# A change to a kernel

A Trainium2 kernel in raw Bass. Each change is traced through the code before it is run; then its result is given, and at the end why.

## The inputs

The reference program's inputs, by name, type and shape:

~~~text
L0_attn_a_x: float32 [1, 1024, 256]
L0_attn_a_wq: float32 [256, 16, 128]
L0_attn_a_wk: float32 [256, 16, 128]
L0_attn_a_wv: float32 [256, 16, 128]
L0_attn_a_wo: float32 [16, 128, 256]
L0_attn_a_q_scale: float32 [128]
L0_attn_a_k_scale: float32 [128]
L0_attn_b_w_attn: float32 [256, 768]
L0_attn_b_b_attn: float32 [768]
L0_attn_b_w_proj: float32 [256, 256]
L0_attn_b_b_proj: float32 [256]
L0_ffn_gate_w: float32 [16, 256]
L0_ffn_w1: float32 [16, 176, 256]
L0_ffn_w2: float32 [16, 256, 176]
L0_ffn_w3: float32 [16, 176, 256]
L0_ffn_sw1: float32 [352, 256]
L0_ffn_sw2: float32 [256, 352]
L0_ffn_sw3: float32 [352, 256]
~~~

## The kernel

This version passes the check below. Parts that the changes do not touch are left out, as marked.

~~~python
from contextlib import ExitStack
import numpy as np
import concourse.bass as bass
from concourse import mybir
F32 = mybir.dt.float32
F32R = mybir.dt.float32r
BF16 = mybir.dt.bfloat16
I32 = mybir.dt.int32
ALU = mybir.AluOpType
ACT = mybir.ActivationFunctionType
AX = mybir.AxisListType
ds = bass.ds
P = 128
N = 1024
E = 256
NT = N // P
NE = E // P
# ... lines 18 to 23 stand in the diff
LN_EPS = 1e-5
RMS_EPS = 1e-6
MASKED = -1e30
class Chain:
    def __init__(self, eng, sem):
        self.eng, self.sem, self.base, self.n = eng, sem, 0, 0
    def begin(self, base):
        self.base, self.n = base, 0
    def __call__(self, ins):
        ins.then_inc(self.sem, 1)
        self.n += 1
        self.eng.wait_ge(self.sem, self.base + self.n)
def after(eng, sem, value):
    if isinstance(value, int) and value <= 0:
        return
    eng.wait_ge(sem, value)
def own_slot(eng, met):
# ... lines 41 to 50 stand in the diff
    rstd = mk.sb("rstd", [P, NT])
    xn = mk.sb("xn", [P, NT, E]) if xn is None else xn
    xps = [mk.ps(f"xps{u}", [P, 2, 2 * P]) for u in range(NT // 2)]
    x_in = [mk.sem(f"x_in{u}") for u in range(2)]
    half_set = mk.sem("half_set")
    var_ready = mk.sem("var_ready")
    rstd_ready = mk.sem("rstd_ready")
    xn_ready = mk.sem("xn_ready")
    transposed = mk.sem("transposed")
    hi_ready = mk.sem("hi_ready")
    lo_ready = mk.sem("lo_ready")
    chain_sem = mk.sem("chain")
    with nc.Block() as block:
        if load is not None or "sync" in more:
            @block.sync
            def _(sp):
                if load is not None:
                    for u in range(2):
                        sp.dma_start(m.x[:, 4 * u:4 * u + 4, :], load[:, 4 * u:4 * u + 4, :]).then_inc(x_in[u], 16)
# ... lines 70 to 72 left out
        def _(pool):
# ... lines 74 to 76 left out
            nc.gpsimd.tensor_tensor(rstd[:], veps[:], minus_half[:], ALU.pow).then_inc(rstd_ready, 1)
            if "pool" in more:
                more["pool"](pool)
# ... lines 80 to 92 stand in the diff
            for t in range(NT):
                nc.vector.tensor_scalar(xn[:, t, :], m.x[:, t, :], mv[:, t, 0:1], rstd[:, t:t + 1],
                                        ALU.subtract, ALU.mult).then_inc(xn_ready, 1)
            for u in range(NT // 2):
                dve.wait_ge(hi_ready, u + 1)
                cols = slice(2 * P * u, 2 * P * (u + 1))
                nc.vector.tensor_tensor(m.xnt_lo[:, :, cols], xps[u][:, :, :], f32(m.xnt_hi[:, :, cols]),
                                        ALU.subtract).then_inc(lo_ready, 1)
# ... lines 101 to 103 left out
        def _(pe):
            for u in range(NT // 2):
                pe.wait_ge(xn_ready, 2 * u + 2)
                for e in range(NE):
                    for j in range(2):
# ... lines 109 to 114 stand in the diff
                more["scalar_first"](act)
            for u in range(NT // 2):
                act.wait_ge(transposed, u + 1)
                cols = slice(2 * P * u, 2 * P * (u + 1))
                if split_f32:
                    nc.scalar.activation(m.xnt[:, :, cols], xps[u][:, :, :], ACT.Copy)
                nc.scalar.activation(m.xnt_hi[:, :, cols], xps[u][:, :, :], ACT.Copy).then_inc(hi_ready, 1)
            if "scalar" in more:
                more["scalar"](act)
def three(nc, out, w_hi, w_lo, x_hi, x_lo, start, stop, **kw):
# ... lines 125 to 131 stand in the diff
    w_raw = [sb(f"w_raw{i}", [P, NE, C3]) for i in range(2)]
    w_hi = sb("w_hi", [P, NE, C3], F32R)
    w_lo = sb("w_lo", [P, NE, C3], F32R)
    wo_raw = sb("wo_raw", [P, HA, E])
    wo_hi = sb("wo_hi", [P, E], F32R)
    wo_lo = sb("wo_lo", [P, E], F32R)
    scales = sb("scales", [P, 2])
    w_in = [sem(f"w_in{i}") for i in range(2)]
    const_in = sem("const_in")
    first_hi = sem("first_hi")
    w_split = sem("w_split")
    def load_first(sp):
        sp.dma_start(w_raw[0][:, :, :], w_qkv[0]).then_inc(w_in[0], 16)
        sp.dma_start(w_raw[1][:, :, :], w_qkv[1]).then_inc(w_in[1], 16)
# ... lines 146 to 151 stand in the diff
    def first_low(pool):
        pool.wait_ge(first_hi, 1)
        nc.gpsimd.tensor_tensor(w_lo[:, :, :], w_raw[0][:, :, :], f32(w_hi[:, :, :]), ALU.subtract).then_inc(w_split, 1)
    with ExitStack() as inner:
        layer_norm(nc, inner, "ln0", m, load=x,
                   more={"sync": load_first, "scalar_first": first_high, "pool": first_low})
# ... lines 158 to 180 left out
    met = sem("met")
# ... lines 182 to 200 left out
    o_lo_out = sem("o_lo_out")
    op_mm = sem("op_mm")
    op_out = sem("op_out")
# ... lines 204 to 210 stand in the diff
            head(c, c, True)
        with eng.Fori(1, PAIRS - 1) as i:
            for c in range(2):
# ... lines 214 to 216 left out
    def bank_of(p, i):
        return pv_ps if isinstance(p, int) and p == 0 and i % 2 else mm_ps
    with nc.Block() as block:
        @block.sync
# ... lines 221 to 234 stand in the diff
                pool.wait_ge(w_in[c], (h // 2 if isinstance(h, int) else h[0]) * 16 + 16)
                after(pool, qkv_mm, (h if isinstance(h, int) else h[1]) * 8)
                own_slot(pool, met)
                nc.gpsimd.tensor_copy(w_hi[:, :, :], w_raw[c][:, :, :]).then_inc(pool_chain.sem, 1)
                pool_chain.n += 1
                pool.wait_ge(pool_chain.sem, pool_chain.base + pool_chain.n)
                nc.gpsimd.tensor_tensor(w_lo[:, :, :], w_raw[c][:, :, :], f32(w_hi[:, :, :]),
                                        ALU.subtract).then_inc(w_split, 1)
            pool_chain = Chain(pool, half_set)
            def prep_batch(p, b):
                tiles = slice(4 * b, 4 * b + 4)
# ... lines 246 to 250 left out
                qk = qkv[:, tiles, 0:2 * DA].rearrange("p t (c d) -> p t c d", d=DA)
                nc.gpsimd.tensor_tensor(qk, qk, rrms[:, tiles, :].unsqueeze(3).broadcast_to([P, 4, 2, DA]),
                                        ALU.mult).then_inc(qk_scaled, 1)
            def prep_v(p, c):
                pool.wait_ge(v_hi_out, p + 1)
                nc.gpsimd.tensor_tensor(v_lo[c][:, :, :], qkv[:, :, 2 * DA:C3], f32(v_hi[c][:, :, :]),
                                        ALU.subtract).then_inc(v_lo_out, 1)
            nc.gpsimd.memset(zeros[:, :], 0.0).then_inc(zeros_set, 1)
            nc.gpsimd.memset(minus_half[:], -0.5).then_inc(half_set, 1)
            pool_chain.n = 1
            pool.wait_ge(half_set, 1)
            prep_batch(0, 0)
# ... lines 263 to 269 stand in the diff
                own_slot(pool, met)
                nc.gpsimd.tensor_copy(wo_hi[:, :], wo_raw[:, ds(h, 1), :].rearrange("p a e -> p (a e)"))\
                    .then_inc(half_set, 1)
                pool_chain.n += 1
                pool.wait_ge(half_set, pool_chain.base + pool_chain.n)
                own_slot(pool, met)
                nc.gpsimd.tensor_tensor(wo_lo[:, :], wo_raw[:, ds(h, 1), :].rearrange("p a e -> p (a e)"),
                                        f32(wo_hi[:, :]), ALU.subtract).then_inc(wo_split, 1)
# ... lines 278 to 300 left out
        def _(act):
# ... lines 302 to 340 left out
            def head(h, par, prep):
                static = isinstance(h, int)
                for t in range(NT):
# ... lines 344 to 356 left out
                        j = (t // 2 + 2) % 4
                        o_out(h * 4 + (t // 2 - 2), j)
                    if prep and t in (3, 5):
# ... lines 360 to 366 stand in the diff
                qk_out(0, 0, b)
            v_out(0, 0)
            exp_of(0, 0, 0, 0)
# ... lines 370 to 374 left out
        def _(dve):
            chain = Chain(dve, chain_sem)
# ... lines 377 to 384 left out
            def mean_squares(p, b):
                tiles = slice(4 * b, 4 * b + 4)
# ... lines 387 to 454 left out
            base = chain.n
            each_head(dve, head)
            pt_out(8 * HA - 1, NT - 1)
            o_out(4 * HA - 2, 2)
            o_out(4 * HA - 1, 3)
# ... lines 460 to 465 stand in the diff
                if i == 0:
                    pe.wait_ge(w_split, p + 1)
                    after(pe, op_out, (p - 2) * 4)
# ... lines 469 to 473 left out
                for e in range(NE):
                    rows = slice(i * P, (i + 1) * P)
# ... lines 476 to 489 left out
            def scores(g, t, c):
                after(pe, s_exp, g - 1)
                for half in range(2):
                    cols = slice(512 * half, 512 * (half + 1))
                    rows = slice(t * P, (t + 1) * P)
# ... lines 495 to 520 left out
            def project(h, j):
# ... lines 522 to 525 left out
                for k in range(2):
                    rows = slice((2 * j + k) * P, (2 * j + k + 1) * P)
# ... lines 528 to 571 left out
            for j in range(4):
                project(HA - 1, j)
def mixture(nc, scope, tag, m, w13, w2a, w2b, shared, more=(), store=None):
    more = dict(more)
    mk = m.inner(scope, tag)
# ... lines 577 to 584 stand in the diff
            more["sync"](sp)
        for c in range(4):
            es = slice(4 * c, 4 * c + 4)
            sp.dma_start(w13_sb[:, es, :, :], w13[:, es]).then_inc(w_in, 16)
        sp.dma_start(w2_sb[:, :, 0, :], w2a).then_inc(w_in, 16)
        sp.wait_ge(w2_zero, 1)
# ... lines 591 to 633 stand in the diff
    b_ht, b_ht_out, b_y, b_y_out = sem("b_ht"), sem("b_ht_out"), sem("b_y"), sem("b_y_out")
    b_stored = [sem(f"b_stored{i}") for i in range(2)]
    a_mm, b_mm, silu_out, h_out, h_t = sem("a_mm"), sem("b_mm"), sem("silu_out"), sem("h_out"), sem("h_t")
    h_hi_out, h_lo_out, y_mm, y_out = sem("h_hi_out"), sem("h_lo_out"), sem("y_mm"), sem("y_out")
    x_out, stored, chain_sem = sem("x_out"), sem("stored"), sem("chain")
    EARLY = 5
    def bc(ap):
        return ap.unsqueeze(2).broadcast_to(G)
    def steps_of_blocks(eng, step):
        fours = (BLOCKS - 5) // 4
        step(1, 1)
        step(2, 2)
        with eng.Fori(0, fours) as i:
            for k in range(3, 7):
                step(i * 4 + k, k % 4)
        for b in range(3 + 4 * fours, BLOCKS - 2):
            step(b, b % 4)
    with nc.Block() as block:
# ... lines 652 to 677 stand in the diff
                    sp.dma_start(store[:, t, :], m.x[:, t, :]).then_inc(stored, 16)
                sp.wait_ge(stored, 16 * NT)
        @block.gpsimd
        def _(pool):
# ... lines 682 to 712 stand in the diff
                act.wait_ge(a_mm, t + 1)
                after(act, h_out, t - 1)
# ... lines 715 to 717 left out
                nc.scalar.activation(ht_hi[t % 2][:, :, :].rearrange("p a b -> p (a b)"), h_ps[0][:, 0:3 * P],
                                     ACT.Copy).then_inc(h_hi_out, 1)
# ... lines 720 to 723 left out
            def xt_out(b, c):
                c %= 2
                act.wait_ge(b_xt, b + 1)
# ... lines 727 to 747 left out
            def step(b, c):
                silu(b + 1, (c + 1) % 4)
                xt_out(b + 2, (c + 2) % 4)
                y_of(b - 1, (c + 3) % 4)
# ... lines 752 to 758 left out
                shared_tile(t)
        @block.vector
# ... lines 761 to 813 stand in the diff
                dve.wait_ge(b_mm, t + 1)
                after(dve, h_t, t - 1)
                V.tensor_tensor(hidden[q][:, 0:F], gated[q][:, :], u_ps[1][:, 0:F], ALU.mult).then_inc(h_out, 1)
                dve.wait_ge(h_hi_out, t + 1)
                V.tensor_tensor(ht_lo[q][:, :, :].rearrange("p a b -> p (a b)"), h_ps[0][:, 0:3 * P],
                                f32(ht_hi[q][:, :, :]).rearrange("p a b -> p (a b)"),
                                ALU.subtract).then_inc(h_lo_out, 1)
            def shared_add(t):
                dve.wait_ge(y_mm, t + 1)
                V.tensor_tensor(m.x[:, t, :], m.x[:, t, :], y_ps[t % 2][:, 0:E], ALU.add).then_inc(y_out, 1)
# ... lines 824 to 830 left out
            def hid(b, c):
# ... lines 832 to 834 left out
                V.tensor_tensor(hid_b[c][:, 0:INTER], act_b[c], u_ps[c][:, INTER:2 * INTER],
                                ALU.mult).then_inc(b_hid, 1)
            def ht_of(b, c):
                c %= 2
                dve.wait_ge(b_ht, b + 1)
# ... lines 840 to 853 stand in the diff
                if t > EARLY:
                    shared_add(t - 1)
# ... lines 856 to 876 stand in the diff
                W = NT * EXPERTS
                ch = chosen[:, :, :].rearrange("p t e -> p (t e)")
                nc.tensor.matmul(out[:, 0:W], m.before[:, :], ch, start=True, stop=False, skip_group_check=True)
# ... lines 880 to 887 left out
            def shared_up(t):
                rows = slice(t * P, (t + 1) * P)
                if t == EARLY:
                    pe.wait_ge(b_hid, BLOCKS)
# ... lines 892 to 972 left out
            def step(b, c):
                up(b + 1, (c + 1) % 4)
                x_t(b + 2, (c + 2) % 4)
                down(b - 1, (c + 3) % 4)
                h_tr(b, c)
# ... lines 978 to 986 left out
def attention_b(nc, scope, m, w, w_proj, b_proj):
    mk = m.inner(scope, "b")
    S = 6 * DB
    VW = 32
    GH = 4
# ... lines 992 to 1005 left out
        zeros_set, v_set = pk.sem("zeros_set"), pk.sem("v_set")
# ... lines 1007 to 1111 left out
    with ExitStack() as inner:
        ak = m.inner(inner, "ba")
        HALF = NT // 2
# ... lines 1115 to 1118 left out
        rest = ak.sb("rest", [P, HALF, GH])
# ... lines 1120 to 1128 left out
        met, parts_zero, vg_ready = ak.sem("met"), ak.sem("parts_zero"), ak.sem("vg_ready")
# ... lines 1130 to 1190 left out
        with nc.Block() as block:
# ... lines 1192 to 1302 left out
            def _(pe):
# ... lines 1304 to 1343 left out
                def times_v(g, n):
                    j, a, half = n // PIECES, n % PIECES // 2, n % 2
                    c, tiles = slots2[j]
# ... lines 1347 to 1359 left out
                def back(g, c, outs):
# ... lines 1361 to 1394 left out
    with ExitStack() as inner:
# ... lines 1396 to 1398 left out
        w_in, hi_set, w_split = ok.sem("w_in"), ok.sem("hi_set"), ok.sem("w_split")
# ... lines 1400 to 1402 left out
        biased, o_t, hi_out, lo_out, y_mm, y_out = (ok.sem("biased"), ok.sem("o_t"), ok.sem("hi_out"), ok.sem("lo_out"),
                                                    ok.sem("y_mm"), ok.sem("y_out"))
        with nc.Block() as block:
# ... lines 1406 to 1418 left out
            def _(dve):
                dve.wait_ge(w_in, 32)
# ... lines 1421 to 1423 left out
                nc.vector.tensor_tensor(m.x[:, :, :], m.x[:, :, :], bias[:, :].unsqueeze(1).broadcast_to([P, NT, E]),
                                        ALU.add).then_inc(biased, 1)
                for u in range(4):
                    dve.wait_ge(hi_out, u + 1)
                    cols = slice(2 * P * u, 2 * P * (u + 1))
                    nc.vector.tensor_tensor(ot_lo[:, :, cols], o_ps[u][:, :, :], f32(ot_hi[:, :, cols]),
                                            ALU.subtract).then_inc(lo_out, 1)
                dve.wait_ge(biased, 1)
# ... lines 1432 to 1437 stand in the diff
                    for e in range(NE):
                        for j in range(2):
                            last = nc.tensor.transpose(o_ps[u][:, e, j * P:(j + 1) * P],
# ... lines 1441 to 1443 left out
                for t in range(NT):
                    pe.wait_ge(lo_out, t // 2 + 1)
                    after(pe, y_out, t - 1)
                    rows = slice(t * P, (t + 1) * P)
# ... lines 1448 to 1451 left out
class SharedExpert:
    def __init__(self, m):
        self.hi13, self.lo13 = m.sb("s13_hi", [P, NE, 2 * F], F32R), m.sb("s13_lo", [P, NE, 2 * F], F32R)
        self.gate = m.sb("gate", [P, NE, EXPERTS])
        self.hi2, self.lo2 = m.sb("s2_hi", [P, 3, E], F32R), m.sb("s2_lo", [P, 3, E], F32R)
    def steps(self, nc, m, gate, s13, s2a, s2b):
# ... lines 1458 to 1462 left out
        def load(sp):
            for (raw, _, _), src in zip(parts, (s13, s2a, s2b)):
                sp.dma_start(raw, src).then_inc(loaded, 16)
            sp.dma_start(self.gate[:, :, :], gate).then_inc(loaded, 16)
# ... lines 1467 to 1474 left out
class AttentionWeights:
# ... lines 1476 to 1479 left out
    def steps(self, nc, m, ones, w_attn, b_attn, rope):
# ... lines 1481 to 1487 left out
        def load(sp):
            sp.dma_start(raw[:, :, :], w_attn).then_inc(loaded, 16)
            sp.dma_start(raw_bias[:, :], b_attn).then_inc(loaded, 16)
            sp.dma_start(turn[:, :, :], rope.broadcast_to([P, 2, E])).then_inc(loaded, 16)
# ... lines 1492 to 1514 left out
        def high(act):
            act.wait_ge(rotated, 2)
            nc.scalar.activation(self.ones[:, :], ones[0:1, :], ACT.Copy)
            for whole, hi, _ in pairs:
                nc.scalar.activation(hi, whole, ACT.Copy).then_inc(hi_set, 1)
        def low(dve):
            dve.wait_ge(hi_set, len(pairs))
            for whole, hi, lo in pairs:
                nc.vector.tensor_tensor(lo, whole, f32(hi), ALU.subtract).then_inc(lo_set, 1)
        return {"sync": load, "pool": rotate, "scalar": high, "vector": low}
class Memory:
    def __init__(self, nc, scope, tag):
        self.nc, self.scope, self.tag = nc, scope, tag
    def inner(self, scope, tag):
        return Memory(self.nc, scope, tag)
    def sb(self, name, shape, dt=F32):
        return self.scope.enter_context(self.nc.sbuf_tensor(f"{self.tag}_{name}", shape, dt))
    def ps(self, name, shape, dt=F32):
        return self.scope.enter_context(self.nc.psum_tensor(f"{self.tag}_{name}", shape, dt))
# ... lines 1534 to 1543 stand in the diff
        m.ident = m.sb("ident", [P, P])
        m.ident_bf = m.sb("ident_bf", [P, P], BF16)
        m.mask = m.sb("mask", [P, P], BF16)
# ... lines 1547 to 1554 stand in the diff
            @block.gpsimd
            def _(pool):
# ... lines 1557 to 1563 left out
                for eye in (m.ident, m.ident_bf):
                    nc.gpsimd.affine_select(out=eye[:, :], in_=eye[:, :], compare_op=ALU.not_equal, fill=1.0,
                                            base=0, pattern=[[-1, P]], channel_multiplier=1)
                nc.gpsimd.affine_select(out=m.mask[:, :], in_=m.mask[:, :], compare_op=ALU.is_ge, fill=MASKED,
                                        base=0, pattern=[[-1, P]], channel_multiplier=1)
                nc.gpsimd.affine_select(out=m.mask_t[:, :], in_=m.mask_t[:, :], compare_op=ALU.is_ge, fill=MASKED,
                                        base=0, pattern=[[1, P]], channel_multiplier=-1)
# ... lines 1571 to 1577 stand in the diff
            with nc.cleanup_on_exit(), ExitStack() as scope:
                mixture(nc, scope, "moe1", m, w13, w2a, w2b, shared,
                        more=weights_b.steps(nc, m.inner(scope, "wb"), m.ones_bf, w_attn, b_attn, rope))
            with ExitStack() as scope:
# ... lines 1582 to 1592 left out
def kernel(**inputs):
# ... lines 1594 to 1597 left out
    def tiles(a):
# ... lines 1599 to 1604 left out
    s13 = np.concatenate([part("L0_ffn_sw1"), part("L0_ffn_sw3")])
    s2 = part("L0_ffn_sw2").T
    arrays = {
# ... lines 1608 to 1617 left out
        "gate": tiles(part("L0_ffn_gate_w").T),
        "w13": np.ascontiguousarray(w13),
        "w2a": np.ascontiguousarray(w2[0:P]),
        "w2b": np.ascontiguousarray(w2[P:INTER]),
# ... lines 1622 to 1630 stand in the diff
    return r.results[0]["out"].transpose(1, 0, 2).reshape(1, N, E)
~~~

## The check

Each version is built for the chip and then run in the instruction-level simulator with its race detector on. The run must end, and the outputs must be finite and agree with the reference within bounds. A version can fail by a data race, a semaphore race, a deadlock, NaN or inf, wrong values, a read of memory that it has not written, or a refusal by the build. The simulator fills memory that was never written with NaN and refuses most reads of bytes that still belong to an earlier tile.

## Change 1, to the kernel above

~~~diff
--- before.py
+++ after.py
@@ -18,6 +18,7 @@
 HA, DA = 16, 128
 HB, DB = 16, 16
 EXPERTS, INTER = 16, 176
+W = E + 1
 BLOCKS = (2 * N + EXPERTS * (P - 1)) // P
 F = 2 * INTER
 F3 = F - 2 * P
@@ -41,10 +42,9 @@
     eng.sem_inc(met, 1)
 def f32(ap):
     return ap.bitcast(F32)
-def layer_norm(nc, scope, tag, m, xn=None, load=None, split_f32=False, more=()):
+def layer_norm(nc, scope, tag, m, xn=None, load=None, split_f32=False, per_pair=None, more=()):
     more = dict(more)
     mk = m.inner(scope, tag)
-    stats = mk.sb("stats", [P, NT, 6])
     mv = mk.sb("mv", [P, NT, 2])
     veps = mk.sb("veps", [P, NT])
     minus_half = mk.sb("minus_half", [P, NT])
@@ -80,13 +80,14 @@
         @block.vector
         def _(dve):
             chain = Chain(dve, chain_sem)
+            if load is not None:
+                for t in range(NT):
+                    if t % 4 == 0:
+                        dve.wait_ge(x_in[t // 4], 16)
+                    last = nc.vector.bn_stats(m.stats[:, t, :], m.x[:, t, :])
+                chain(last)
             for t in range(NT):
-                if load is not None and t % 4 == 0:
-                    dve.wait_ge(x_in[t // 4], 16)
-                last = nc.vector.bn_stats(stats[:, t, :], m.x[:, t, :])
-            chain(last)
-            for t in range(NT):
-                last = nc.vector.bn_aggr(mv[:, t, :], stats[:, t, :])
+                last = nc.vector.bn_aggr(mv[:, t, :], m.stats[:, t, :])
             chain(last)
             nc.vector.tensor_scalar(veps[:], mv[:, :, 1], LN_EPS, None, ALU.add).then_inc(var_ready, 1)
             dve.wait_ge(rstd_ready, 1)
@@ -109,6 +110,12 @@
                         last = nc.tensor.transpose(xps[u][:, e, j * P:(j + 1) * P],
                                                    xn[:, 2 * u + j, e * P:(e + 1) * P], m.ident[:, :])
                 last.then_inc(transposed, 1)
+                if per_pair is not None and u > 0:
+                    pe.wait_ge(hi_ready, u)
+                    per_pair(u - 1)
+            if per_pair is not None:
+                pe.wait_ge(hi_ready, NT // 2)
+                per_pair(NT // 2 - 1)
         @block.scalar
         def _(act):
             if "scalar_first" in more:
@@ -125,7 +132,7 @@
     nc.tensor.matmul(out, w_hi, x_hi, start=start, stop=False, **kw)
     nc.tensor.matmul(out, w_hi, x_lo, start=False, stop=False, **kw)
     return nc.tensor.matmul(out, w_lo, x_hi, start=False, stop=stop, **kw)
-def attention_a(nc, scope, m, x, w_qkv, w_o, q_scale, k_scale, more):
+def attention_a(nc, scope, m, x, w_qkv, w_o, q_scale, k_scale, rank, steps, dest, more):
     mk = m.inner(scope, "a")
     sb, ps, sem = mk.sb, mk.ps, mk.sem
     C3 = 3 * DA
@@ -146,6 +153,8 @@
         sp.dma_start(scales[:, 0:1], q_scale).then_inc(const_in, 16)
         sp.dma_start(scales[:, 1:2], k_scale).then_inc(const_in, 16)
         sp.dma_start(wo_raw[:, :, :], w_o).then_inc(const_in, 16)
+        for tile, src in ((m.rank[:, :], rank), (m.steps[:, :], steps), (m.dest[:, :, :], dest)):
+            sp.dma_start(tile, src).then_inc(const_in, 16)
     def first_high(act):
         act.wait_ge(w_in[0], 16)
         nc.scalar.activation(w_hi[:, :, :], w_raw[0][:, :, :], ACT.Copy).then_inc(first_hi, 1)
@@ -204,7 +213,7 @@
     rs_ready = sem("rs_ready")
     chain_sem = sem("chain")
     xs_cleared, zeros_set = sem("xs_cleared"), sem("zeros_set")
-    zeros = sb("zeros", [P, E])
+    zeros = sb("zeros", [P, W])
     PAIRS = HA // 2
     def each_head(eng, head):
         for c in range(2):
@@ -221,14 +230,15 @@
         def _(sp):
             more["sync"](sp)
             sp.wait_ge(zeros_set, 1)
-            sp.dma_start(m.xs.rearrange("b p c -> p b c"),
-                         zeros[:, :].unsqueeze(1).broadcast_to([P, BLOCKS, E])).then_inc(xs_cleared, 16)
+            for rows in m.xs.values():
+                sp.dma_start(rows.rearrange("b p c -> p b c"),
+                             zeros[:, :].unsqueeze(1).broadcast_to([P, BLOCKS, W])).then_inc(xs_cleared, 16)
             with sp.Fori(1, PAIRS) as i:
                 for c in range(2):
                     sp.wait_ge(w_split, i * 2 + (c - 1))
                     sp.dma_start(w_raw[c][:, :, :],
                                  w_qkv[ds(i * 2 + c, 1)].rearrange("a p e c -> (a p) e c")).then_inc(w_in[c], 16)
-            sp.wait_ge(xs_cleared, 16)
+            sp.wait_ge(xs_cleared, 32)
         @block.gpsimd
         def _(pool):
             def split_w(h, c):
@@ -263,7 +273,7 @@
             prep_batch(0, 1)
             split_w(1, 1)
             prep_v(0, 0)
-            pool.wait_ge(const_in, 48)
+            pool.wait_ge(const_in, 96)
             base = pool_chain.n
             def split_wo(h):
                 after(pool, op_mm, h * 4)
@@ -360,7 +370,7 @@
                         qk_out(h + 1, 1 - par, (t - 3) // 2)
                     if prep and t == 4:
                         v_out(h + 1, 1 - par)
-            act.wait_ge(const_in, 48)
+            act.wait_ge(const_in, 96)
             for i in range(NT):
                 qkv_tile(0, i)
             for b in range(2):
@@ -460,6 +470,9 @@
             invert(HA - 1, 1)
             for j in range(4):
                 project(HA - 1, 1, j)
+                dve.wait_ge(op_out, 4 * HA - 3 + j)
+                for t in (2 * j, 2 * j + 1):
+                    nc.vector.bn_stats(m.stats[:, t, :], m.x[:, t, :])
         @block.tensor
         def _(pe):
             def qkv_tile(p, i):
@@ -577,8 +590,10 @@
     sb, ps, sem = mk.sb, mk.ps, mk.sem
     w13_sb = sb("w13_sb", [P, EXPERTS, NE, 2 * INTER])
     w2_sb = sb("w2_sb", [P, EXPERTS, 2, E])
-    xn = sb("xn", [P, NT, E])
-    w_in, w2_zero = sem("w_in"), sem("w2_zero")
+    rows_sb = [sb(f"rows{i}", [P, NT, W]) for i in range(2)]
+    xn = rows_sb[0][:, :, 0:E]
+    x_ps = [ps("x_ps0", [P, 512])]
+    w_in, w2_zero, logits = sem("w_in"), sem("w2_zero"), sem("logits")
     R2 = INTER - P
     def load_weights(sp):
         if "sync" in more:
@@ -591,43 +606,49 @@
         sp.dma_start(w2_sb[0:R2, :, 1, :], w2b).then_inc(w_in, 16)
     def zero_rows(pool):
         nc.gpsimd.memset(w2_sb[:, :, 1, :], 0.0).then_inc(w2_zero, 1)
+    def gate_pair(u):
+        for t in (2 * u, 2 * u + 1):
+            for e in range(NE):
+                last = nc.tensor.matmul(x_ps[0][:, t * EXPERTS:(t + 1) * EXPERTS], m.xnt[:, e, t * P:(t + 1) * P],
+                                        shared.gate[:, e, :], start=e == 0, stop=e == NE - 1)
+        last.then_inc(logits, 1)
     with ExitStack() as inner:
-        layer_norm(nc, inner, f"{tag}_ln", m, xn=xn, split_f32=True, more={"sync": load_weights, "pool": zero_rows})
+        layer_norm(nc, inner, f"{tag}_ln", m, xn=xn, split_f32=True, per_pair=gate_pair,
+                   more={"sync": load_weights, "pool": zero_rows})
     G = [P, NT, EXPERTS]
-    shifted, prob = sb("shifted", G), sb("prob", G)
-    rank = sb("rank", [P, EXPERTS])
-    hit, pick = sb("hit", G), [sb(f"pick{i}", G) for i in range(2)]
+    shifted, prob, rest = sb("shifted", G), sb("prob", G), sb("rest", G)
+    G2 = [P, 2, NT, EXPERTS]
+    pick, hit2 = sb("pick", G2), sb("hit2", G2)
+    hit = hit2[:, 0]
     chosen = sb("chosen", G, BF16)
-    top = [sb(f"top{i}", [P, NT]) for i in range(2)]
+    top, picked = sb("top", [P, 2, NT]), sb("picked", [P, 2, NT])
     total, rtotal, key = sb("total", [P, NT]), sb("rtotal", [P, NT]), sb("key", [P, NT])
-    slot = [sb(f"slot{i}", [P, NT]) for i in range(2)]
-    slot_i = [sb(f"slot_i{i}", [P, NT], I32) for i in range(2)]
-    steps = sb("steps", [P, NT])
-    over = sb("over", [P, EXPERTS, NT])
-    used = sb("used", [P, EXPERTS])
-    scan = [sb(f"scan{i}", [P, 2 * EXPERTS]) for i in range(2)]
-    base = sb("base", [P, EXPERTS])
+    slot_i = sb("slot_i", [P, 2, NT], I32)
+    over = rest[:, :, :].rearrange("p t e -> p (t e)").rearrange("p (e t) -> p e t", t=NT)
+    scan = [sb(f"scan{i}", [P, 2 * EXPERTS]) for i in range(3)]
     count_b = sb("count_b", [1, BLOCKS, EXPERTS])
     owner = sb("owner", [1, BLOCKS])
     owner_i = sb("owner_i", [1, BLOCKS], I32)
-    xg = [sb(f"xg{i}", [P, E]) for i in range(4)]
+    xg = [sb(f"xg{i}", [P, W]) for i in range(4)]
+    dest_b = [sb(f"dest_b{i}", [P, 1], I32) for i in range(4)]
     xt = [sb(f"xt{i}", [P, NE, P]) for i in range(2)]
     hid_b = [sb(f"hid_b{i}", [P, 2 * P]) for i in range(2)]
     ht_b = [sb(f"ht_b{i}", [P, 2, P]) for i in range(2)]
     y_b = [sb(f"y_b{i}", [P, E]) for i in range(2)]
-    back = [xn, sb("back", [P, NT, E])]
+    back = [rows[:, :, 0:E] for rows in rows_sb]
     gated = [sb(f"gated{i}", [P, F]) for i in range(2)]
     act_b = [g[:, 0:INTER] for g in gated]
     hidden = [sb(f"hidden{i}", [P, 3 * P]) for i in range(2)]
     ht_hi = [sb(f"ht_hi{i}", [P, 3, P], F32R) for i in range(2)]
     ht_lo = [sb(f"ht_lo{i}", [P, 3, P], F32R) for i in range(2)]
     u_ps = [ps(f"u_ps{i}", [P, 512]) for i in range(2)]
-    x_ps = [ps(f"x_ps{i}", [P, 512]) for i in range(2)]
+    x_ps.append(ps("x_ps1", [P, 512]))
     h_ps = [ps(f"h_ps{i}", [P, 512]) for i in range(2)]
     y_ps = [ps(f"y_ps{i}", [P, 512]) for i in range(2)]
-    consts, logits, less_max, exped = sem("consts"), sem("logits"), sem("less_max"), sem("exped")
+    consts, rows_copied, less_max, exped = sem("consts"), sem("rows_copied"), sem("less_max"), sem("exped")
+    dests_set, b_dest, total_set = sem("dests_set"), sem("b_dest"), sem("total_set")
     chosen_set, counted, slots_set, owners_set = sem("chosen_set"), sem("counted"), sem("slots_set"), sem("owners_set")
-    scattered = sem("scattered")
+    scattered, met = sem("scattered"), sem("met")
     gathered = [sem(f"gathered{i}") for i in range(2)]
     xg_in = [sem(f"xg_in{i}") for i in range(4)]
     b_xt, b_xt_out, b_up, b_silu, b_hid = sem("b_xt"), sem("b_xt_out"), sem("b_up"), sem("b_silu"), sem("b_hid")
@@ -652,26 +673,27 @@
         @block.sync
         def _(sp):
             def load(b, c):
-                src = m.xs[ds(b, 1)].rearrange("a p c -> (a p) c")
+                src = m.xs[tag][ds(b, 1)].rearrange("a p c -> (a p) c")
                 sp.dma_start(xg[c][:, :], src).then_inc(xg_in[c], 16)
-            def save(b, c):
-                c %= 2
-                sp.wait_ge(b_y_out, b + 1)
-                dst = m.ys[ds(b, 1)].rearrange("a p c -> (a p) c")
-                sp.dma_start(dst, y_b[c][:, :]).then_inc(b_stored[c], 16)
             sp.wait_ge(scattered, 16 * 2 * NT)
             for b in range(4):
                 load(b, b)
-            sp.wait_ge(b_xt, 1)
-            load(4, 0)
             def step(b, c):
                 if not (isinstance(b, int) and b + 4 >= BLOCKS):
                     sp.wait_ge(b_xt, b + 1)
+                    sp.wait_ge(b_dest, b + 1)
                     load(b + 4, c)
-                save(b - 1, (c + 3) % 4)
+            step(0, 0)
             steps_of_blocks(sp, step)
-            for b in range(BLOCKS - 3, BLOCKS):
-                save(b, b % 2)
+            sp.wait_ge(b_stored[0], 16 * ((BLOCKS + 1) // 2))
+            sp.wait_ge(b_stored[1], 16 * (BLOCKS // 2))
+            results = m.ys[1:1 + 2 * N].rearrange("(p t i) c -> p i t c", t=NT, i=2)
+            for h in range(2):
+                tiles = slice(4 * h, 4 * h + 4)
+                for i in range(2):
+                    sp.dma_start(back[i][:, tiles, :], results[:, i, tiles, :]).then_inc(gathered[h], 16)
+            for h in range(2):
+                sp.wait_ge(gathered[h], 32)
             if store is not None:
                 for t in range(NT):
                     sp.wait_ge(x_out, t + 1)
@@ -682,31 +704,37 @@
             for i in range(2):
                 nc.gpsimd.memset(hidden[i][:, F:3 * P], 0.0)
                 nc.gpsimd.memset(hid_b[i][:, INTER:2 * P], 0.0)
+            for i in range(3):
                 nc.gpsimd.memset(scan[i][:, 0:EXPERTS], 0.0)
-            for e in range(EXPERTS):
-                nc.gpsimd.memset(rank[:, e:e + 1], float(EXPERTS - e))
-            for j in range(NT):
-                nc.gpsimd.memset(steps[:, j:j + 1], float(P * j))
             for b in range(BLOCKS):
                 last = nc.gpsimd.memset(count_b[:, b, :], float(b))
             last.then_inc(consts, 1)
+            for i in range(2):
+                nc.gpsimd.tensor_copy(rows_sb[i][:, :, E:E + 1].bitcast(I32), m.dest[:, i, :].unsqueeze(2))\
+                    .then_inc(dests_set, 1)
             if "pool" in more:
                 more["pool"](pool)
+            pool.wait_ge(dests_set, 2)
+            pool.wait_ge(rows_copied, 1)
             pool.wait_ge(slots_set, 1)
             for t in range(NT):
                 for i in range(2):
-                    nc.gpsimd.indirect_dma_start(m.xs.rearrange("b p c -> (b p) c"),
-                                                 bass.IndirectOffsetOnAxis(ap=slot_i[i][:, t:t + 1], axis=0),
-                                                 xn[:, t, :], None).then_inc(scattered, 16)
-            pool.wait_ge(b_stored[0], 16 * ((BLOCKS + 1) // 2))
-            pool.wait_ge(b_stored[1], 16 * (BLOCKS // 2))
-            for t in range(NT):
-                for i in range(2):
-                    nc.gpsimd.indirect_dma_start(back[i][:, t, :], None, m.ys.rearrange("b p c -> (b p) c"),
-                                                 bass.IndirectOffsetOnAxis(ap=slot_i[i][:, t:t + 1], axis=0))\
-                        .then_inc(gathered[t // 4], 16)
+                    nc.gpsimd.indirect_dma_start(m.xs[tag].rearrange("b p c -> (b p) c"),
+                                                 bass.IndirectOffsetOnAxis(ap=slot_i[:, i, t:t + 1], axis=0),
+                                                 rows_sb[i][:, t, :], None).then_inc(scattered, 16)
+            def send(b, c):
+                pool.wait_ge(b_dest, b + 1)
+                pool.wait_ge(b_y_out, b + 1)
+                own_slot(pool, met)
+                nc.gpsimd.indirect_dma_start(m.ys, bass.IndirectOffsetOnAxis(ap=dest_b[c][:, :], axis=0),
+                                             y_b[c % 2][:, :], None).then_inc(b_stored[c % 2], 16)
+            send(0, 0)
+            steps_of_blocks(pool, send)
+            for b in range(BLOCKS - 2, BLOCKS):
+                send(b, b % 4)
         @block.scalar
         def _(act):
+            nc.scalar.activation(rows_sb[1][:, :, 0:E], xn, ACT.Copy).then_inc(rows_copied, 1)
             act.wait_ge(less_max, 1)
             nc.scalar.activation(prob[:, :, :], shifted[:, :, :], ACT.Exp).then_inc(exped, 1)
             def shared_tile(t):
@@ -761,53 +789,56 @@
         def _(dve):
             chain = Chain(dve, chain_sem)
             V = nc.vector
-            dve.wait_ge(logits, 1)
+            dve.wait_ge(logits, NT // 2)
             lg = x_ps[0][:, 0:NT * EXPERTS].rearrange("p (t e) -> p t e", e=EXPERTS)
+            rank = m.rank[:, :].unsqueeze(1).broadcast_to(G)
             chain(V.tensor_reduce(key[:, :], lg, AX.X, ALU.max))
             V.tensor_tensor(shifted[:, :, :], lg, bc(key[:, :]), ALU.subtract).then_inc(less_max, 1)
-            dve.wait_ge(exped, 1)
-            chain(V.tensor_reduce(total[:, :], prob[:, :, :], AX.X, ALU.add))
-            chain(V.reciprocal(rtotal[:, :], total[:, :]))
-            chain(V.tensor_tensor(prob[:, :, :], prob[:, :, :], bc(rtotal[:, :]), ALU.mult))
-            dve.wait_ge(consts, 1)
-            def choose(scores, i):
-                chain(V.tensor_reduce(top[i][:, :], scores[:, :, :], AX.X, ALU.max))
-                chain(V.tensor_tensor(hit[:, :, :], scores[:, :, :], bc(top[i][:, :]), ALU.is_equal))
-                chain(V.tensor_tensor(hit[:, :, :], hit[:, :, :],
-                                      rank[:, :].unsqueeze(1).broadcast_to(G), ALU.mult))
-                chain(V.tensor_reduce(key[:, :], hit[:, :, :], AX.X, ALU.max))
-                chain(V.tensor_tensor(pick[i][:, :, :], hit[:, :, :], bc(key[:, :]), ALU.is_equal))
-            choose(prob, 0)
-            chain(V.scalar_tensor_tensor(out=shifted[:, :, :], in0=pick[0][:, :, :], scalar=-2.0,
-                                         in1=prob[:, :, :], op0=ALU.mult, op1=ALU.add))
-            choose(shifted, 1)
-            V.tensor_tensor(chosen[:, :, :], pick[0][:, :, :], pick[1][:, :, :], ALU.add).then_inc(chosen_set, 1)
+            dve.wait_ge(less_max, 1)
+            chain(V.scalar_tensor_tensor(out=hit, in0=shifted[:, :, :], scalar=0.0, in1=rank,
+                                         op0=ALU.is_equal, op1=ALU.mult))
+            chain(V.tensor_reduce(key[:, :], hit, AX.X, ALU.max))
+            chain(V.tensor_tensor(pick[:, 0], hit, bc(key[:, :]), ALU.is_equal))
+            chain(V.scalar_tensor_tensor(out=rest[:, :, :], in0=pick[:, 0], scalar=MASKED,
+                                         in1=shifted[:, :, :], op0=ALU.mult, op1=ALU.add))
+            chain(V.tensor_reduce(key[:, :], rest[:, :, :], AX.X, ALU.max))
+            chain(V.tensor_tensor(hit, rest[:, :, :], bc(key[:, :]), ALU.is_equal))
+            chain(V.tensor_tensor(hit, hit, rank, ALU.mult))
+            chain(V.tensor_reduce(key[:, :], hit, AX.X, ALU.max))
+            chain(V.tensor_tensor(pick[:, 1], hit, bc(key[:, :]), ALU.is_equal))
+            V.tensor_tensor(chosen[:, :, :], pick[:, 0], pick[:, 1], ALU.add).then_inc(chosen_set, 1)
             dve.wait_ge(counted, 1)
             earlier = x_ps[1][:, 0:NT * EXPERTS].rearrange("p (t e) -> p t e", e=EXPERTS)
             counts = x_ps[1][:, NT * EXPERTS:NT * EXPERTS + EXPERTS]
-            chain(V.tensor_tensor(over[:, :, :], counts.unsqueeze(2).broadcast_to([P, EXPERTS, NT]),
-                                  steps[:, :].unsqueeze(1).broadcast_to([P, EXPERTS, NT]), ALU.is_gt))
-            chain(V.tensor_reduce(used[:, :], over[:, :, :], AX.X, ALU.add))
-            chain(V.tensor_copy(scan[0][:, EXPERTS:2 * EXPERTS], used[:, :]))
+            chain(V.tensor_tensor(over, counts.unsqueeze(2).broadcast_to([P, EXPERTS, NT]),
+                                  m.steps[:, :].unsqueeze(1).broadcast_to([P, EXPERTS, NT]), ALU.is_gt))
+            dve.wait_ge(consts, 1)
+            chain(V.tensor_reduce(scan[0][:, EXPERTS:2 * EXPERTS], over, AX.X, ALU.add))
             for k in range(4):
-                a, b, s = scan[k % 2], scan[(k + 1) % 2], 1 << k
+                a, b, s = scan[(0, 1, 2, 1)[k]], scan[(1, 2, 1, 2)[k]], 1 << k
                 chain(V.tensor_tensor(b[:, EXPERTS:2 * EXPERTS], a[:, EXPERTS:2 * EXPERTS],
                                       a[:, EXPERTS - s:2 * EXPERTS - s], ALU.add))
-            ends = scan[0][:, EXPERTS:2 * EXPERTS]
-            chain(V.tensor_tensor(base[:, :], ends, used[:, :], ALU.subtract))
-            chain(V.scalar_tensor_tensor(out=prob[:, :, :], in0=base[:, :].unsqueeze(1).broadcast_to(G),
+            ends = scan[2][:, EXPERTS:2 * EXPERTS]
+            starts = scan[2][:, EXPERTS - 1:2 * EXPERTS - 1]
+            chain(V.scalar_tensor_tensor(out=rest[:, :, :], in0=starts.unsqueeze(1).broadcast_to(G),
                                          scalar=float(P), in1=earlier, op0=ALU.mult, op1=ALU.add))
-            for i in range(2):
-                chain(V.tensor_tensor(hit[:, :, :], prob[:, :, :], pick[i][:, :, :], ALU.mult))
-                chain(V.tensor_reduce(slot[i][:, :], hit[:, :, :], AX.X, ALU.add))
-                last = V.tensor_copy(slot_i[i][:, :], slot[i][:, :])
-                if i == 0:
-                    chain(last)
-            last.then_inc(slots_set, 1)
+            chain(V.tensor_tensor(hit2[:, :, :, :], rest[:, :, :].unsqueeze(1).broadcast_to(G2), pick[:, :, :, :],
+                                  ALU.mult))
+            chain(V.tensor_reduce(picked[:, :, :], hit2[:, :, :, :], AX.X, ALU.add))
+            V.tensor_copy(slot_i[:, :, :], picked[:, :, :]).then_inc(slots_set, 1)
             chain(V.tensor_tensor(count_b[:, :, :], ends[0:1, :].unsqueeze(1).broadcast_to([1, BLOCKS, EXPERTS]),
                                   count_b[:, :, :], ALU.is_le))
             chain(V.tensor_reduce(owner[:, :], count_b[:, :, :], AX.X, ALU.add))
             V.tensor_scalar(owner_i[:, :], owner[:, :], float(EXPERTS - 1), None, ALU.min).then_inc(owners_set, 1)
+            dve.wait_ge(exped, 1)
+            dve.wait_ge(slots_set, 1)
+            chain(V.tensor_reduce(total[:, :], prob[:, :, :], AX.X, ALU.add))
+            chain(V.reciprocal(rtotal[:, :], total[:, :]))
+            chain(V.tensor_tensor(hit2[:, :, :, :], prob[:, :, :].unsqueeze(1).broadcast_to(G2), pick[:, :, :, :],
+                                  ALU.mult))
+            chain(V.tensor_reduce(picked[:, :, :], hit2[:, :, :, :], AX.X, ALU.add))
+            chain(V.tensor_tensor(top[:, :, :], picked[:, :, :], rtotal[:, :].unsqueeze(1).broadcast_to([P, 2, NT]),
+                                  ALU.mult))
             def shared_tile(t):
                 q = t % 2
                 dve.wait_ge(silu_out, t + 1)
@@ -840,14 +871,22 @@
                 after(dve, b_y, b - 1)
                 V.tensor_copy(ht_b[c][:, :, :].rearrange("p a b -> p (a b)"), h_ps[c][:, 0:2 * P])\
                     .then_inc(b_ht_out, 1)
+            def dest_of(b, c):
+                dve.wait_ge(b_xt, b + 1)
+                if not (isinstance(b, int) and b < 4):
+                    dve.wait_ge(b_stored[c % 2], 16 * (b // 2 - 1) if isinstance(b, int) else (b - c % 2) * 8 - 16)
+                V.tensor_copy(dest_b[c][:, :], xg[c][:, E:E + 1].bitcast(I32)).then_inc(b_dest, 1)
             hid(0, 0)
+            dest_of(0, 0)
             ht_of(0, 0)
             hid(1, 1)
             def step(b, c):
+                dest_of(b, c)
                 ht_of(b, c)
                 hid(b + 1, (c + 1) % 4)
             steps_of_blocks(dve, step)
-            step(BLOCKS - 2, (BLOCKS - 2) % 2)
+            step(BLOCKS - 2, (BLOCKS - 2) % 4)
+            dest_of(BLOCKS - 1, (BLOCKS - 1) % 4)
             ht_of(BLOCKS - 1, (BLOCKS - 1) % 2)
             for t in range(EARLY, NT):
                 shared_tile(t)
@@ -856,21 +895,22 @@
             shared_add(NT - 1)
             dve.wait_ge(y_out, NT)
             for t in range(NT):
-                dve.wait_ge(gathered[t // 4], 16 * 8)
+                dve.wait_ge(gathered[t // 4], 32)
                 for i in range(2):
-                    last = V.scalar_tensor_tensor(out=m.x[:, t, :], in0=back[i][:, t, :], scalar=top[i][:, t:t + 1],
+                    last = V.scalar_tensor_tensor(out=m.x[:, t, :], in0=back[i][:, t, :], scalar=top[:, i, t:t + 1],
                                                   in1=m.x[:, t, :], op0=ALU.mult, op1=ALU.add)
                     if i == 0:
                         chain(last)
                 last.then_inc(x_out, 1)
+                if store is None:
+                    if t:
+                        dve.wait_ge(x_out, t)
+                        V.bn_stats(m.stats[:, t - 1, :], m.x[:, t - 1, :])
+            if store is None:
+                dve.wait_ge(x_out, NT)
+                V.bn_stats(m.stats[:, NT - 1, :], m.x[:, NT - 1, :])
         @block.tensor
         def _(pe):
-            for t in range(NT):
-                for e in range(NE):
-                    last = nc.tensor.matmul(x_ps[0][:, t * EXPERTS:(t + 1) * EXPERTS],
-                                            m.xnt[:, e, t * P:(t + 1) * P], shared.gate[:, e, :],
-                                            start=e == 0, stop=e == NE - 1)
-            last.then_inc(logits, 1)
             def count():
                 pe.wait_ge(chosen_set, 1)
                 out = x_ps[1]
@@ -1432,6 +1472,8 @@
                 for t in range(NT):
                     dve.wait_ge(y_mm, t + 1)
                     nc.vector.tensor_tensor(m.x[:, t, :], m.x[:, t, :], y_ps[t % 2][:, 0:E], ALU.add).then_inc(y_out, 1)
+                    dve.wait_ge(y_out, t + 1)
+                    nc.vector.bn_stats(m.stats[:, t, :], m.x[:, t, :])
             @block.tensor
             def _(pe):
                 for u in range(4):
@@ -1534,10 +1576,11 @@
     def sem(self, name):
         return self.nc.alloc_semaphore(f"{self.tag}_{name}")
 def program(nc, x, w_qkv, w_o, q_scale, k_scale, w_attn, b_attn, rope, w_proj, b_proj, gate, w13, w2a, w2b,
-            s13, s2a, s2b, out):
+            s13, s2a, s2b, rank, steps, dest, out):
     with ExitStack() as ctx:
         m = Memory(nc, ctx, "m")
         m.x = m.sb("x", [P, NT, E])
+        m.stats = m.sb("stats", [P, NT, 6])
         m.xnt = m.sb("xnt", [P, NE, N])
         m.xnt_hi = m.sb("xnt_hi", [P, NE, N], F32R)
         m.xnt_lo = m.sb("xnt_lo", [P, NE, N], F32R)
@@ -1547,8 +1590,12 @@
         m.mask_t = m.sb("mask_t", [P, P], BF16)
         m.before = m.sb("before", [P, P], BF16)
         m.ones_bf = m.sb("ones_bf", [P, P], BF16)
-        m.xs = nc.dram_tensor("sorted_rows", (BLOCKS, P, E), F32, kind="Internal").ap()
-        m.ys = nc.dram_tensor("sorted_results", (BLOCKS, P, E), F32, kind="Internal").ap()
+        m.rank = m.sb("rank", [P, EXPERTS])
+        m.steps = m.sb("steps", [P, NT])
+        m.dest = m.sb("dest", [P, 2, NT], I32)
+        m.xs = {tag: nc.dram_tensor(f"sorted_rows_{tag}", (BLOCKS, P, W), F32, kind="Internal").ap()
+                for tag in ("moe1", "moe3")}
+        m.ys = nc.dram_tensor("results", (1 + 2 * N, E), F32, kind="Internal").ap()
         shared = SharedExpert(m)
         made = m.sem("made")
         with nc.Block() as block:
@@ -1571,7 +1618,7 @@
                 nc.gpsimd.affine_select(out=m.before[:, :], in_=m.before[:, :], compare_op=ALU.is_gt, fill=0.0,
                                         base=0, pattern=[[1, P]], channel_multiplier=-1)
         with nc.cleanup_on_exit(), ExitStack() as scope:
-            attention_a(nc, scope, m, x, w_qkv, w_o, q_scale, k_scale,
+            attention_a(nc, scope, m, x, w_qkv, w_o, q_scale, k_scale, rank, steps, dest,
                         more=shared.steps(nc, m.inner(scope, "sh"), gate, s13, s2a, s2b))
         with ExitStack() as until_b:
             weights_b = AttentionWeights(m.inner(until_b, "wb"))
@@ -1622,9 +1669,13 @@
         "s13": tiles(s13.T),
         "s2a": tiles(s2[0:2 * P]),
         "s2b": np.ascontiguousarray(s2[2 * P:F]),
+        "rank": np.tile(EXPERTS - np.arange(EXPERTS, dtype=np.float32), (P, 1)),
+        "steps": np.tile(P * np.arange(NT, dtype=np.float32), (P, 1)),
+        "dest": 1 + np.arange(2 * N, dtype=np.int32).reshape(P, NT, 2).swapaxes(1, 2),
     }
     nc = bacc.Bacc("TRN2", target_bir_lowering=False, num_devices=1)
-    aps = [nc.dram_tensor(f"in_{name}", a.shape, F32, kind="ExternalInput").ap() for name, a in arrays.items()]
+    aps = [nc.dram_tensor(f"in_{name}", a.shape, I32 if a.dtype == np.int32 else F32, kind="ExternalInput").ap()
+           for name, a in arrays.items()]
     out = nc.dram_tensor("out", (P, NT, E), F32, kind="ExternalOutput").ap()
     program(nc, *aps, out)
     r = run_bass_kernel_spmd(nc, [{f"in_{name}": a for name, a in arrays.items()}], core_ids=[0])
~~~

### Trace

1. The diff, in order:
- Global `W = E + 1`.
- `layer_norm`: statistics move to a persistent `m.stats`; `per_pair` hook on PE.
- `attention_a`: three more DMAs on `const_in`, `zeros` widened, two clears on `xs_cleared`, `bn_stats` after the last projections.
- `mixture`: `rows_sb`, an early `x_ps0`, `gate_pair`, and a shorter routing chain over `rest`, `hit2`, `scan[0..2]`.
- `sp`: loads wait on `b_dest`; plain gathers replace indirect ones.
- `pool`: `send` scatters results to `m.ys`; `dve`: `dest_of`.
- `attention_b` and the mixture tail: `bn_stats`.
- `program`/`kernel`: `m.rank`, `m.steps`, `m.dest`, two `m.xs`, `m.ys` of 2049 rows.

2. Does the name `W` clash? `W = NT * EXPERTS` is indented under `def count()`, so it is local there. `mixture` reads the global, 257.

3. Who writes `m.stats` before each `bn_aggr`? With `load`, the same DVE writes all eight tiles and `chain(last)` waits. For moe1, `attention_a` waits `op_out` at `4 * HA - 3 + j`: 61, 62, 63, 64, which is 60 from fifteen heads plus j + 1, then writes tiles 2j and 2j+1. For `attention_b`, the mixture with `store is None` writes t-1 after `x_out` reaches t, and tile 7 after 8. For moe3, `attention_b` writes each tile after `y_out` t+1. All four norms have a writer, with a block end between for the three without `load`.

4. Constants: six DMAs of 16 give 96, the full sum, so a partial mix cannot meet the two printed waits. Two clears give 32, also the full sum. `dest[p,i,t] = 1 + 16p + 2t + i`, which matches `"(p t i) c -> p i t c"` on `m.ys[1:1+2N]`. Argument order `rank, steps, dest` agrees with the dictionary.

5. `gate_pair` on PE: u=0 transposes only; u=1 waits `hi_ready` 1 and does pair 0; after the loop `hi_ready` 4 and pair 3. ACT writes `m.xnt` just before the `xnt_hi` instruction that increments. Is the first write complete by then? The Trainium skill's PSUM page describes the ScalarE queue as strict FIFO, and the increment sits on the later ACT instruction. `logits` reaches 4, as DVE waits. Banks: four `xps` plus `x_ps0` is five, later 1 + 7 = 8. Each `start` clears the bank's bits, but each tile's two-matmul group ends before the next begins.

6. Routing. `shifted` is complete through `less_max` before `hit` is formed; ACT only reads it. `pick` 0 and 1 use `key` with a chain after each rewrite. `over` lies on `rest`, 128 words each; the last reader of `rest`, the `is_equal`, is chained earlier. Scan: 0→1 (s=1), 1→2 (2), 2→1 (4), 1→2 (8). `consts` covers the three zeroed lower halves before use. `starts` is columns 15..30, whose first is zero: an exclusive prefix. `hit2` has three free dims 2, 8, 16, no more than `prep_batch`'s `[P, 4, 2, DA]` on the same instruction. `picked` is rewritten only after `slots_set`, and `top` is exp over total, chained.

7. `rows_sb` before the scatter: columns 0..255 of tile 0 come from the norm's block, of tile 1 from ACT (`rows_copied`), column 256 from Pool (`dests_set` 2). Pool waits all three and `slots_set`. The integer column travels as bytes by DMA; the I32-to-I32 copy carries at most 2048, below 2^24, where the Vector page says conversion is exact.

8. Block loop: BLOCKS = 4080 // 128 = 31, `fours` = 6, so the loop covers 3..26 and the tail 27, 28. SP: `step(0,0)` loads 4; b=26 loads 30; 27 and 28 skip. Each load waits `b_xt` and `b_dest` at b+1, so `xg[c]` has been read by both PE and DVE.

9. Can `dest_b[c]` be overwritten while `send(b-4)` reads it? Register b=3, c=3: 2*8-16 = 0, no older user. b=4: 16, block 0 landed. b=7: 32, blocks 1 and 3. b=29: 16*13 = 208, odd blocks 1..25. b=30: 224, even 0..26. Exact at every point. DVE's last calls use c = 1 and c = 2 for 29 and 30, as does Pool's `range(29, 31)`.

10. Deadlock? `dest_of(b)` at DVE step b needs PE's transpose of b, issued in PE step b-2, and the store of b-4, whose `ht_of` came four DVE steps earlier. Load b+4 needs `dest_of(b)`, and PE wants it at step b+2. Nothing points backwards. SP ends on 16*16 and 16*15, the totals for even and odd blocks.

11. `y_b[c % 2]` is read by `send` after `b_y_out` b+1. Its reuse wait inside `y_of` is left out; it counts `b_stored`, whose increments keep value and order, now from Pool.

12. Padding rows: 31*128 - 2048 = 1920 slots hold cleared rows, so their index is 0 and they all write row 0 of `m.ys`. Is that a fault? The DMA page warns that a repeated index keeps one writer's data. Row 0 lies outside `m.ys[1:1+2N]`, so its content is never read, and the 2048 real indices are distinct. Sends of neighbouring blocks may be in flight together and both touch row 0. Whether the detector resolves indirect rows and objects is not settled by the code; the Trainium skill does not say.

13. Gather: `back[i]` overwrites `rows_sb`. SP has waited `scattered` 256, and Pool issued those after `rows_copied`, so both readers are done. Two DMAs give `gathered[h]` 32, the full sum. Every row 1..2048 was written, with both `b_stored` totals waited first.

14. Space: `rows_sb` adds 64 bytes, `hit2` and `rest` about 1 KiB, while `over`, `used`, `base` and the slot tiles leave; growth is small.

15. Everything traced closes. The riskiest access is the shared dump row 0 under overlapping sends; the slice starting at row 1 keeps its value out of the result, leaving a possible detector complaint as the main doubt. The forecast is a pass.

Verdict before the run: it passes the check (chance of passing: 71 in 100).

### Result

The version failed with a data race.

~~~text
RaceCondition: Single-core race (core 0)
WRITE(results) without proper synchronization with prior op WRITE(results) that updates moe1_b_stored1 to 80, but this WRITE only waited on moe1_b_stored1 >= 64. Both are SDMA packets (numbered per (queue, engine) ring, over the whole run, in the order their producers registered them): prior is packets on SWDGE queue 0 (qPoolDynamic) engines 0,1,2,3,4,5,6,7,8,9,10,11,12,13,14,15 (#25 on engine 0); current is packet #26 on SWDGE queue 0 (qPoolDynamic) engine 15: one is a single packet on engine 15 and the other is sprayed over several engines, of which that one is not known to move, alone, the  [cut]
Prior Instruction I-5226 :  PL DMACopy out=[dt.float32@results_set:[[256, 2049], [1, 256]]] in=[dt.float32@moe1_y_b1_set:[[256, 128], [1, 256]], dt.int32@moe1_dest_b1_set:[[1, 128], [1, 1]], R[Pool_last_index_5224]] queue=qPoolDynamic mode=Copy oob_is_err=True cce_op=AluOpType.bypass single_packet=False ant_dge_precooked=False  update:S[moe1_b_stored1]+=16
Current Instruction I-5234 :  PL DMACopy out=[dt.float32@results_set:[[256, 2049], [1, 256]]] in=[dt.float32@moe1_y_b0_set:[[256, 128], [1, 256]], dt.int32@moe1_dest_b2_set:[[1, 128], [1, 1]], R[Pool_last_index_5232]] queue=qPoolDynamic mode=Copy oob_is_err=True cce_op=AluOpType.bypass single_packet=False ant_dge_precooked=False  update:S[moe1_b_stored0]+=16
~~~

## Why change 1 failed

Another version passed the same check. Against the failing version (the hunks that bear on the fault; 5 others are left out):

~~~diff
--- before.py
+++ after.py
@@ -143,6 +143,8 @@
     wo_hi = sb("wo_hi", [P, E], F32R)
     wo_lo = sb("wo_lo", [P, E], F32R)
     scales = sb("scales", [P, 2])
+    spare_ids = sb("spare_ids", [P, 4], I32)
+    const_loads = 7
     w_in = [sem(f"w_in{i}") for i in range(2)]
     const_in = sem("const_in")
     first_hi = sem("first_hi")
@@ -153,7 +155,7 @@
         sp.dma_start(scales[:, 0:1], q_scale).then_inc(const_in, 16)
         sp.dma_start(scales[:, 1:2], k_scale).then_inc(const_in, 16)
         sp.dma_start(wo_raw[:, :, :], w_o).then_inc(const_in, 16)
-        for tile, src in ((m.rank[:, :], rank), (m.steps[:, :], steps), (m.dest[:, :, :], dest)):
+        for tile, src in ((m.rank[:, :], rank), (m.steps[:, :], steps), (m.dest[:, :, :], dest), (spare_ids[:, :], spare)):
             sp.dma_start(tile, src).then_inc(const_in, 16)
     def first_high(act):
         act.wait_ge(w_in[0], 16)
@@ -213,7 +215,7 @@
     rs_ready = sem("rs_ready")
     chain_sem = sem("chain")
     xs_cleared, zeros_set = sem("xs_cleared"), sem("zeros_set")
-    zeros = sb("zeros", [P, W])
+    blank = sb("blank", [P, 4, W])
     PAIRS = HA // 2
     def each_head(eng, head):
         for c in range(2):
@@ -231,14 +233,16 @@
             more["sync"](sp)
             sp.wait_ge(zeros_set, 1)
             for rows in m.xs.values():
-                sp.dma_start(rows.rearrange("b p c -> p b c"),
-                             zeros[:, :].unsqueeze(1).broadcast_to([P, BLOCKS, W])).then_inc(xs_cleared, 16)
+                for k in range(4):
+                    dst = rows[k::4].rearrange("b p c -> p b c")
+                    sp.dma_start(dst, blank[:, k:k + 1, :].broadcast_to([P, dst.shape[1], W]))\
+                        .then_inc(xs_cleared, 16)
             with sp.Fori(1, PAIRS) as i:
                 for c in range(2):
                     sp.wait_ge(w_split, i * 2 + (c - 1))
                     sp.dma_start(w_raw[c][:, :, :],
                                  w_qkv[ds(i * 2 + c, 1)].rearrange("a p e c -> (a p) e c")).then_inc(w_in[c], 16)
-            sp.wait_ge(xs_cleared, 32)
+            sp.wait_ge(xs_cleared, 16 * 8)
         @block.gpsimd
         def _(pool):
             def split_w(h, c):
@@ -265,7 +269,9 @@
                 pool.wait_ge(v_hi_out, p + 1)
                 nc.gpsimd.tensor_tensor(v_lo[c][:, :, :], qkv[:, :, 2 * DA:C3], f32(v_hi[c][:, :, :]),
                                         ALU.subtract).then_inc(v_lo_out, 1)
-            nc.gpsimd.memset(zeros[:, :], 0.0).then_inc(zeros_set, 1)
+            nc.gpsimd.memset(blank[:, :, 0:E], 0.0)
+            pool.wait_ge(const_in, const_loads * 16)
+            nc.gpsimd.tensor_copy(blank[:, :, E:W].bitcast(I32), spare_ids[:, :].unsqueeze(2)).then_inc(zeros_set, 1)
             nc.gpsimd.memset(minus_half[:], -0.5).then_inc(half_set, 1)
             pool_chain.n = 1
             pool.wait_ge(half_set, 1)
@@ -687,7 +693,7 @@
             steps_of_blocks(sp, step)
             sp.wait_ge(b_stored[0], 16 * ((BLOCKS + 1) // 2))
             sp.wait_ge(b_stored[1], 16 * (BLOCKS // 2))
-            results = m.ys[1:1 + 2 * N].rearrange("(p t i) c -> p i t c", t=NT, i=2)
+            results = m.ys[0:2 * N].rearrange("(p t i) c -> p i t c", t=NT, i=2)
             for h in range(2):
                 tiles = slice(4 * h, 4 * h + 4)
                 for i in range(2):
@@ -1595,7 +1601,7 @@
         m.dest = m.sb("dest", [P, 2, NT], I32)
         m.xs = {tag: nc.dram_tensor(f"sorted_rows_{tag}", (BLOCKS, P, W), F32, kind="Internal").ap()
                 for tag in ("moe1", "moe3")}
-        m.ys = nc.dram_tensor("results", (1 + 2 * N, E), F32, kind="Internal").ap()
+        m.ys = nc.dram_tensor("results", (2 * N + 4 * P, E), F32, kind="Internal").ap()
         shared = SharedExpert(m)
         made = m.sem("made")
         with nc.Block() as block:
@@ -1671,7 +1677,8 @@
         "s2b": np.ascontiguousarray(s2[2 * P:F]),
         "rank": np.tile(EXPERTS - np.arange(EXPERTS, dtype=np.float32), (P, 1)),
         "steps": np.tile(P * np.arange(NT, dtype=np.float32), (P, 1)),
-        "dest": 1 + np.arange(2 * N, dtype=np.int32).reshape(P, NT, 2).swapaxes(1, 2),
+        "dest": np.ascontiguousarray(np.arange(2 * N, dtype=np.int32).reshape(P, NT, 2).swapaxes(1, 2)),
+        "spare": np.ascontiguousarray(2 * N + np.arange(4 * P, dtype=np.int32).reshape(4, P).T),
     }
     nc = bacc.Bacc("TRN2", target_bir_lowering=False, num_devices=1)
     aps = [nc.dram_tensor(f"in_{name}", a.shape, I32 if a.dtype == np.int32 else F32, kind="ExternalInput").ap()
~~~

The message names two scatters into `results`. Prior I-5226 uses `moe1_y_b1` and `moe1_dest_b1` and takes `moe1_b_stored1` to 80, the fifth odd block, 9. Current I-5234 uses `y_b0` and `dest_b2`, so block 10.

Padding slots of `m.xs` keep the cleared zero in column E, so `dest_of` hands `send` index 0 for each and neighbouring blocks write row 0 of `m.ys`. `send(10)` waits `b_dest` and `b_y_out`, which imply only `b_stored1 >= 64`, odd blocks 1 to 7. That 64 likely comes from the `y_b[1]` reuse wait in lines left out. Nothing ahead of `send(10)` waits for 80; `dest_of(13)` is the first printed wait that does. The message prints no row, but real indices are distinct, so row 0 is the only row two blocks can share; the repair below changes the padding rows, adds no wait between neighbouring sends in the hunks shown, and passes.

The deciding rule is the check's own: two unordered writes to the same DRAM bytes. The DMA page agrees that DMAs on one queue are not ordered.

The repair gives padding slot p of block b row 2N + 128(b % 4) + p, through `blank`, `rows[k::4]` and `spare`. Blocks b and b+4 still share rows, but `dest_of` already waits on `b_stored` for b-4. This cures the overlap.

By the code the overlap does not reach the result: `m.ys[1:1 + 2 * N]` never reads row 0, whichever writer lands. Not run on a chip.

The trace in hindsight. Step 12 found the place and put the wrong test to it. It established that neighbouring sends "may be in flight together and both touch row 0", but answered the question of a fault by the unread value: "its content is never read". The check fails on an unordered pair of accesses to the same DRAM when one is a write, whether or not the value matters.

It also left the detector's view open, though either reading was bad: if rows are not resolved, all of `m.ys` overlaps; if they are, row 0 does.

Step 9 tested `send(b-4)` against the reuse of `dest_b[c]` but never set `send(b)` beside `send(b-1)`. The printed waits in `send`, `b_dest` and `b_y_out` at b+1, contain no `b_stored` of the other parity. With 1920 padding slots over 31 blocks, adjacent padded blocks were to be expected.

Step 15 then named this very access the riskiest, yet wrote "Everything traced closes" and forecast a pass on the strength of the slice, which orders nothing.

To carry over. When an indirect scatter sends unused rows to a shared dump row, check that scatters in flight together are ordered or have separate dump rows. That nobody reads the row protects the result but does not satisfy a race detector.
